# A change to a kernel

A Trainium2 kernel in raw Bass. Each change is traced through the code before it is run; then its result is given, and at the end why.

## The inputs

The reference program's inputs, by name, type and shape:

~~~text
x: float32 [6250, 256]
src: int32 [100000]
dst: int32 [100000]
edge_type_16: int32 [100000]
L0_gnn_relvectors: float32 [16, 256]
L0_gnn_w_ih: float32 [768, 256]
L0_gnn_w_hh: float32 [768, 256]
L0_gnn_b_ih: float32 [768]
L0_gnn_b_hh: float32 [768]
L0_ffn_sW1: float32 [256, 256]
L0_ffn_sb1: float32 [256]
L0_ffn_sW2: float32 [256, 128]
L0_ffn_sb2: float32 [128]
L0_ffn_sW3: float32 [128, 256]
L0_ffn_sb3: float32 [256]
L0_ffn_eW1: float32 [4, 256, 128]
L0_ffn_eb1: float32 [4, 128]
L0_ffn_eW2: float32 [4, 128, 64]
L0_ffn_eb2: float32 [4, 64]
L0_ffn_eW3: float32 [4, 64, 256]
L0_ffn_eb3: float32 [4, 256]
L0_ffn_gW: float32 [256, 4]
L0_ffn_gb: float32 [4]
L1_gnn_W: float32 [256, 256]
L1_gnn_b: float32 [256]
L1_ffn_Wr: float32 [256, 8]
L1_ffn_br: float32 [8]
L1_ffn_ln_g: float32 [8, 256]
L1_ffn_ln_b: float32 [8, 256]
L1_ffn_W1: float32 [8, 256, 1024]
L1_ffn_b1: float32 [8, 1024]
L1_ffn_W2: float32 [8, 1024, 256]
L1_ffn_b2: float32 [8, 256]
~~~

## The kernel

This version passes the check below. Parts that the changes do not touch are left out, as marked.

~~~python
from contextlib import ExitStack
import concourse.bass as bass
from concourse import mybir
F32 = mybir.dt.float32
BF16 = mybir.dt.bfloat16
FR = mybir.dt.float32r
I32 = mybir.dt.int32
ALU = mybir.AluOpType
ACT = mybir.ActivationFunctionType
AX = mybir.AxisListType.X
ds = bass.ds
P = 128
# ... lines 13 to 18 left out
NPAD = NT * P
GW = 4
GROUPS = NT // GW
# ... lines 22 to 28 left out
PASS = BLOCKS + M
# ... lines 30 to 32 left out
BIG = float(1 << 20)
# ... lines 34 to 38 left out
E1 = 8
TT = 256
SUB = TT // P
CAP = NPAD + TT
YB = 4
ECOLS = CAP // P
LCOLS = E1 * ECOLS + SUB
TURN_CREDIT = 3
CREDIT = 1
LOOP = "the loop's bounds and the edge windows keep it inside"
def program(nc, a, out):
    assert NT == GROUPS * GW + 1 and EP * EJ * P >= NE and BLOCKS % M == 0 and PASS % M == 0
    def narrow(value, low, high):
        return nc.s_assert_within(value, low, high, skip_runtime_bounds_check_because=LOOP)
    with ExitStack() as ctx:
# ... lines 54 to 59 left out
        table1 = nc.dram_tensor("table1", (NPAD, PARTS * D), BF16).ap()
        table2 = nc.dram_tensor("table2", (NPAD, PARTS * D), BF16).ap()
        normal = nc.dram_tensor("normal", (NPAD, D), F32).ap()
        results = nc.dram_tensor("results", (2 * NPAD + TT, D), F32).ap()
# ... lines 64 to 74 left out
        lists = sb("lists", [1, 3 * E1 + 1], I32)
        ts_idx = sb("ts_idx", [P, GW, E1], F32)
        def x_cols(first, count):
            return x_res[:, ds(first * D, count * D)]
# ... lines 79 to 97 left out
        def settled(eng):
            eng.sem_inc(waits_passed, 1)
        def halves(w):
            return [(half, 2 * half, min(2, w - 2 * half)) for half in range((w + 1) // 2)]
        class Chain:
            def __init__(self, eng, name, per):
                self.eng, self.sem, self.per = eng, sem(name), per
            def begin(self, round_):
                base = round_ * self.per
                self.base, self.n = base if isinstance(base, int) else self.eng.snap(base), 0
            def link(self, instruction):
                self.n += 1
                instruction.then_inc(self.sem, 1)
                self.eng.wait_ge(self.sem, self.base + self.n)
            def end(self):
                assert self.n <= self.per, self.n
                if self.n < self.per:
                    self.eng.sem_inc(self.sem, self.per - self.n)
# ... lines 116 to 120 left out
        def ln_variance(dve, chain, var_ready, w, w0, stats_, mean_var_):
            settled(dve)
# ... lines 123 to 125 left out
            settled(dve)
# ... lines 127 to 145 left out
        Wr = sb("Wr", [P, C, E1], F32, graph)
        gcnT = sb("gcnT", [P, C, D], F32, graph)
        br = sb("br", [1, E1], F32, graph)
# ... lines 149 to 185 left out
        iw = [sb(f"iw{n}", [P, n_], I32, setup) for n, n_ in enumerate((P, NT, NT * EJ, EJ, GW * E1))]
# ... lines 187 to 213 left out
        def table1_groups(eng, stages):
            with eng.Fori(0, GROUPS // 2) as pair:
# ... lines 216 to 247 left out
        with nc.Block() as block:
            @block.sync
            def _(sp):
                sp.wait_ge(edges_clear, 1)
                full = NE // (EJ * P)
                left = NE - full * EJ * P
                for n, name in enumerate(("dst", "src", "edge_type_16")):
                    e = a[name]
                    sp.dma_start(edge_i[n][0:full, :],
                                 e[0:full * EJ * P].rearrange("(p c) -> p c", p=full)).then_inc(edges_loaded, 16)
                    sp.dma_start(edge_i[n][full:full + 1, 0:left],
                                 e[full * EJ * P:NE].rearrange("(p c) -> p c", p=1)).then_inc(edges_loaded, 16)
                sp.dma_start(x_res[:, 0:(NT - 1) * D].rearrange("p (t d) -> p t d", d=D),
                             a["x"][0:(NT - 1) * P, :].rearrange("(t p) d -> p t d", p=P)).then_inc(x_loaded, 16)
                sp.dma_start(x_res[0:N - (NT - 1) * P, (NT - 1) * D:NT * D],
                             a["x"][(NT - 1) * P:N, :]).then_inc(x_tail_loaded, 16)
                sp.sem_inc(s_left, CREDIT + 1)
                sp.wait_ge(lohi_ready, 2)
                sp.dma_start(free_after[:, :], free_i[0:NT, :]).then_inc(free_stored, 16)
                def store(g, w, buffers):
                    part_ = buffers[5]
                    sp.wait_ge(s_lo, TURN_CREDIT + 2 * g + (2 if w > 1 else 1))
                    sp.dma_start(table1[ds(g * W, w * P), :].rearrange("(t p) d -> p t d", p=P),
                                 part_[:, 0:w, :]).then_inc(s_out, 16)
                    sp.wait_ge(s_out, 16 * g + 16)
                    sp.sem_inc(s_left, 1)
                table1_groups(sp, lambda g, w, buffers: [lambda: store(g, w, buffers)])
                sp.wait_ge(free_stored, 16)
            @block.gpsimd
            def _(pool):
# ... lines 278 to 281 left out
                nc.gpsimd.iota(iw[4][:, :], pattern=[[0, GW], [1, E1]], base=0, channel_multiplier=0).then_inc(iotas, 1)
# ... lines 283 to 295 left out
            def _(act):
                n = 0
                def load(dst, src):
                    nonlocal n
                    n += 1
                    act.dma_start(dst, src, allow_slow_non_contiguous=True).then_inc(loads_done, 16)
# ... lines 302 to 326 left out
                weights["loads"] = n
                def stages(g, w, buffers):
                    _, mean_var_, stdev_, _, h4_, part_, rest_ = buffers
                    def high():
                        for half, lo, k in halves(w):
                            act.wait_ge(s_h, g + 1)
                            act.wait_ge(s_left, g + CREDIT)
# ... lines 334 to 347 left out
                for dst, blocks in ((wihT, 6), (whhT, 6)):
                    for c in range(C):
                        for j0 in range(0, blocks, 4):
# ... lines 351 to 353 left out
                            nc.scalar.activation(dst[0][:, c, j0 * P:(j0 + k) * P], bank[(turned - 1) % 6][:, 0:k * P],
                                                 ACT.Copy).then_inc(raw_high, 1)
                act.wait_ge(consts_ready, 4)
                act.sem_inc(s_mid, TURN_CREDIT)
                act.sem_inc(s_lo, TURN_CREDIT)
# ... lines 359 to 361 left out
            def _(dve):
                chain = Chain(dve, "setup_chain", 96)
                chain.begin(0)
# ... lines 365 to 375 left out
                nc.vector.tensor_copy(ts_idx[:, :, :], iw[4][:, :].rearrange("p (t j) -> p t j", j=E1))
# ... lines 377 to 391 left out
                chain.link(nc.vector.scalar_tensor_tensor(ov2[0:EP], wlow[0:EP], float(P), low, ALU.add, ALU.is_gt))
# ... lines 393 to 399 left out
                for n in range(3):
                    dst = (dstT, srcT, typeT)[n]
                    c0 = 0 if n == 1 else U
                    view = dst[:, c0:c0 + CHUNKS].rearrange("p (k j) -> p j k", j=EJ)
# ... lines 404 to 418 left out
                first, last, seen, bump, nth, top, spare_a, spare_b = (tables[:, k, :] for k in range(8))
# ... lines 420 to 432 left out
                chain.link(nc.vector.scalar_tensor_tensor(spare_b, upto[0:1, 0:NT], float(SPAN), last, ALU.mult, ALU.add))
# ... lines 434 to 439 left out
                chain.link(nc.vector.tensor_tensor(bump, first, seen, ALU.is_lt))
                chain.link(nc.vector.tensor_copy(nth, bump))
                nth = scan(nth, spare_b, ALU.add)
                chain.link(nc.vector.scalar_tensor_tensor(top, nth, float(PASS), last, ALU.mult, ALU.add))
                chain.link(nc.vector.tensor_scalar(top[:, 0:1], top[:, 0:1], 0.0, None, ALU.max))
                top = scan(top, first, ALU.max)
                chain.link(nc.vector.tensor_scalar(last, nth, float(PASS), 1.0, ALU.mult, ALU.subtract))
                chain.link(nc.vector.tensor_tensor(last, last, bump, ALU.mult))
                chain.link(nc.vector.tensor_tensor(top[:, 0:NT - 1], top[:, 0:NT - 1], last[:, 1:NT], ALU.max))
                chain.link(nc.vector.tensor_scalar(top[:, NT - 1:NT], nth[:, NT - 1:NT], float(PASS), float(BLOCKS - 1),
# ... lines 450 to 457 left out
                chain.link(nc.vector.tensor_scalar(last, nth, -float(PASS), 1.0, ALU.mult, ALU.add))
                nc.vector.tensor_tensor(windows[:, 2 * NT + 1:3 * NT], last[:, 1:NT], top[:, 0:NT - 1], ALU.add)
                chain.link(nc.vector.tensor_scalar(early[:, :], windows[:, NT:2 * NT], float(MH), None, ALU.min))
                nc.vector.memset(at_block[0:NT, 1, :], 1.0)
                chain.link(nc.vector.tensor_tensor(nth, nth, bump, ALU.subtract))
                chain.link(nc.vector.scalar_tensor_tensor(bump[:, 1:NT], nth[:, 1:NT], -float(PASS), top[:, 0:NT - 1],
# ... lines 464 to 470 left out
                nc.vector.tensor_scalar(at_block[0:NT, 0, :], upto[0:NT, :], float(M), col[0:NT, 0:1],
# ... lines 472 to 476 left out
                def columns(first):
                    return ident[0:G_ROWS, first:first + E0].unsqueeze(2).to_broadcast([G_ROWS, E0, 64])
# ... lines 479 to 482 left out
                dve.wait_ge(loads_done, 16 * weights["loads"])
# ... lines 484 to 491 left out
                for dst, blocks in ((wihT, 6), (whhT, 6)):
                    for c in range(C):
                        for j0 in range(0, blocks, 4):
# ... lines 495 to 498 left out
                            nc.vector.tensor_tensor(dst[1][:, c, o], bank[(turned - 1) % 6][:, 0:k * P],
                                                    dst[0][:, c, o].bitcast(F32), ALU.subtract).then_inc(raw_copied, 1)
# ... lines 501 to 509 left out
                def stages(g, w, buffers):
                    stats_, mean_var_, stdev_, rstd_, h4_, part_, rest_ = buffers
                    def variance():
                        variance_chain.begin(g)
                        ln_variance(dve, variance_chain, s_var, w, g * GW, stats_, mean_var_)
                    def normalise():
                        rstd_chain.begin(g)
                        ln_rstd_(dve, rstd_chain, s_std, g, w, stdev_, rstd_)
                        nc.vector.tensor_copy(ln_mean[:, ds(g * GW, w)], mean_var_[:, 0:w, 0])
                        nc.vector.tensor_copy(ln_rstd[:, ds(g * GW, w)], rstd_[:, 0:w])
# ... lines 520 to 536 left out
            def _(pe):
# ... lines 538 to 567 left out
                pe.wait_ge(loads_done, 16 * weights["loads"])
# ... lines 569 to 592 left out
        def window_first(eng, t):
            return eng.value_load(windows[0:1, ds(t, 1)], min_val=0, max_val=NT * PASS)
        def ring(eng, n, blocks):
            return narrow(eng.snap((n % blocks) * U), 0, (blocks - 1) * U)
        def pool_chunks(pool, q):
            count = pool.value_load(passes[0:1, 0:1], min_val=1, max_val=NT)
            with pool.Fori(0, count) as p:
                pool.dma_start(frees[:, :], free_after[ds(p, 1), :]).then_inc(q.frees, 16)
                pool.wait_ge(q.frees, p * 16 + 16)
                settled(pool)
                def ready(i, blocks):
                    pool.wait_ge(q.landed[i % M], p * (BLOCKS // M * 16 * U) + (i // M + 1) * (16 * U))
                    pool.sem_inc(q.rows_ready, blocks)
                for i in range(BLOCKS):
                    pool.wait_ge(q.used, pool.value_load(frees[0:1, i:i + 1], min_val=1, max_val=NT * (PASS + 1) + MH))
                    settled(pool)
# ... lines 609 to 613 left out
                    if i > 0:
                        ready(i - 1, 1)
                ready(BLOCKS - 1, 1 + PASS - BLOCKS)
        def dve_onehots(dve, q, t, late):
            if late:
                blocks = dve.value_load(windows[0:1, ds(t + NT, 1)], min_val=1, max_val=PASS + 1)
                with dve.If(blocks > MH):
                    dve_onehots_of(dve, q, t, MH, blocks)
            else:
                dve_onehots_of(dve, q, t, 0, dve.value_load(early[0:1, ds(t, 1)], min_val=1, max_val=MH))
        def dve_onehots_of(dve, q, t, j0, j1):
            before = dve.snap(window_first(dve, t) + t)
            first = dve.value_load(windows[0:1, ds(t + 2 * NT, 1)], min_val=0, max_val=PASS)
            base = tbase[:, ds(t, 1)]
            def block_onehots(j):
                n = dve.snap(before + j)
                k = narrow(dve.snap((first + j) * U), 0, KCOLS - U)
                slot = ring(dve, n, MH)
                dve.wait_ge(q.used, n + 1)
                last = nc.vector.scalar_tensor_tensor(
                    onehot[:, ds(slot, U), :], iota_row[:, :].unsqueeze(1).to_broadcast([P, U, P]), base,
                    dstT[:, ds(k, U)].unsqueeze(2).to_broadcast([P, U, P]), ALU.add, ALU.is_equal)
                if q.with_types:
                    last = nc.vector.tensor_tensor(
                        typehot[:, ds(slot, U), :], iota_row[:, 0:RELS].unsqueeze(1).to_broadcast([P, U, RELS]),
                        typeT[:, ds(k, U)].unsqueeze(2).to_broadcast([P, U, RELS]), ALU.is_equal)
                last.then_inc(q.hot, 1)
            with dve.Fori(j0, j1) as j:
                block_onehots(j)
        def pe_window(pe, q, t, acc):
            first = window_first(pe, t)
            blocks = pe.value_load(windows[0:1, ds(t + NT, 1)], min_val=1, max_val=PASS + 1)
# ... lines 646 to 648 left out
            with pe.Fori(0, blocks) as j:
                m = pe.snap(first + j)
                n = pe.snap(m + t)
                slot, hot_slot = ring(pe, m, M), ring(pe, n, MH)
                row0 = narrow(pe.snap(slot * (PARTS * D)), 0, (M - 1) * U * PARTS * D)
                hot0 = narrow(pe.snap(hot_slot * P), 0, (MH - 1) * U * P)
                type0 = narrow(pe.snap(hot_slot * RELS), 0, (MH - 1) * U * RELS) if q.with_types else None
                pe.wait_ge(q.hot, n + 1)
                pe.wait_ge(q.rows_ready, m + 1)
                for s in range(U):
                    hot = hots[:, ds(hot0 + s * P, P)]
                    for part_ in range(PARTS):
                        last = nc.tensor.matmul(acc[:, 0:D], hot, ring_rows[:, ds(row0 + (s * PARTS + part_) * D, D)],
                                                start=False, stop=False, skip_group_check=True)
                    if q.with_types:
                        last = nc.tensor.matmul(acc[:, D:width], hot, types[:, ds(type0 + s * RELS, RELS)],
# ... lines 665 to 676 left out
        def router_buffers(name, where):
            f = {k: sb(f"{name}_{k}", [P, GW, E1], F32, where) for k in ("lg", "ex", "p", "c", "eq1", "eq2", "p2")}
# ... lines 679 to 726 left out
        def pe_d1(pe, g, w):
# ... lines 728 to 746 left out
            def products(acc, o, terms, begin, end, waits=()):
                steps = [(w_half, m_half, k) for w_, m_ in terms
                         for w_half, m_half in ((w_[0], m_[0]), (w_[1], m_[0]), (w_[0], m_[1])) for k in range(C)]
                for at, (w_half, m_half, k) in enumerate(steps):
# ... lines 751 to 753 left out
                    last = nc.tensor.matmul(acc, w_half[:, k, o:o + P], m_half[:, k, 0:n],
                                            start=begin and at == 0, stop=end and at == len(steps) - 1)
# ... lines 756 to 778 left out
        def turn(g, w, b0, b1, ready, done, pe):
            pe.wait_ge(S[ready], g + 1)
# ... lines 781 to 814 left out
        def pe_d4(pe, g, w):
# ... lines 816 to 826 left out
            def l3(half_of, j, weight, begin, end):
                for half, lo, k in halves(w):
                    for i in range(lo, lo + k):
                        last = nc.tensor.matmul(bank[3 + half][:, (i - lo) * D:(i - lo + 1) * D],
                                                half_of[:, j, i * P:(i + 1) * P], weight, start=begin and i == lo,
# ... lines 832 to 910 left out
        def act_d5(act, g, w):
# ... lines 912 to 916 left out
            for half, lo, k in halves(w):
                act.wait_ge(S["r1_done"], CREDIT + 2 * g + half + 1)
# ... lines 919 to 924 left out
            act.wait_ge(S["lo_done"], CREDIT + 2 * g + 2)
            act.dma_start(table2[ds(first_window(g) * P, w * P), :].rearrange("(t p) d -> p t d", p=P),
                          part[:, 0:w, :]).then_inc(S["table2_out"], 16)
        def normalised(dve, g, w):
            dve.wait_ge(S["hT_ps"], g)
            for i in range(w):
                t = first_window(g) + i
                last = nc.vector.tensor_scalar(h4_in[:, i, :], x_cols(t, 1), ln_mean[:, ds(t, 1)], ln_rstd[:, ds(t, 1)],
# ... lines 933 to 940 left out
        def dve_d1(dve, chain, g, w):
            n = w * P
            chain.begin(g)
# ... lines 944 to 947 left out
            nc.vector.reciprocal(inv_deg[:, ds(first_window(g), w)], deg[:, 0:w])
# ... lines 949 to 964 left out
        def dve_d2(dve, chain, g, w):
# ... lines 966 to 971 left out
            if not (isinstance(g, int) and g == 0):
                dve.wait_ge(S["hi_done"], CREDIT + 2 * g)
            ln_apply(first_window(g), w).then_inc(S["h1_ready"], 1)
        def dve_d3(dve, chain, g, w):
# ... lines 976 to 995 left out
            dve.sem_inc(S["gates_ready"], 1)
# ... lines 997 to 1015 left out
        def dve_d5(dve, chain, g, w):
            if not (isinstance(g, int) and g == GROUPS):
                normalised(dve, g + 1, GW)
            for half, lo, k in halves(w):
                dve.wait_ge(S["hi_done"], CREDIT + 2 * g + half + 1)
                dve.wait_ge(S["lo_done"], CREDIT + 2 * g)
# ... lines 1022 to 1037 left out
        def run_graph(gather, steps, eng):
# ... lines 1039 to 1043 left out
            with eng.Fori(2, GROUPS + 1) as g:
# ... lines 1045 to 1050 left out
        def dve_gather(dve, q, evacuate):
            def gather(g, i):
# ... lines 1053 to 1058 left out
                else:
                    with dve.If(t + 1 < NT):
                        dve_onehots(dve, q, narrow(t + 1, 0, NT - 1), False)
                evacuate(dve, g, i)
            return gather
        with nc.Block() as block:
# ... lines 1065 to 1068 left out
            def _(pe):
                pe.sem_inc(q1.used, MH)
# ... lines 1071 to 1073 left out
            def _(act):
                act.sem_inc(S["hi_done"], CREDIT)
                act.sem_inc(S["lo_done"], CREDIT)
                act.dma_start(spare[:, 0:1], zeros[:, 0:1], allow_slow_non_contiguous=True).then_inc(S["table2_out"], 16)
                run_graph(lambda g, i: None,
                          [lambda g, w, f=f: f(act, g, w) for f in (act_d1, act_d2, act_d3, act_d4, act_d5)], act)
                act.wait_ge(S["table2_out"], 16 * (GROUPS + 2))
            @block.vector
            def _(dve):
                chain = Chain(dve, "layer0_chain", 64)
                dve.sem_inc(S["r1_done"], CREDIT)
                for at in (G_ONE, G_AGAIN + E0):
                    nc.vector.memset(gate_rows[:, :, at:at + 1].bitcast(F32), 1.0)
                normalised(dve, 0, 1)
                run_graph(dve_gather(dve, q1, evacuate1),
                          [lambda g, w, f=f: f(dve, chain, g, w) for f in (dve_d1, dve_d2, dve_d3, dve_d4, dve_d5)], dve)
        layer0.close()
        ffn = ctx.enter_context(ExitStack())
        W1 = sb("W1", [P, C, H], F32, ffn)
        W2 = sb("W2", [P, HC, D], F32, ffn)
        W1_high, W1_low = ([sb(f"W1_{n}0", [P, C, H], FR, ffn)] for n in ("high", "low"))
        W2_high, W2_low = ([sb(f"W2_{n}0", [P, HC, D], FR, ffn)] for n in ("high", "low"))
        b2 = [sb(f"b2_{b}", [P, D], F32, ffn) for b in range(2)]
        b1 = [sb(f"b1_{b}", [P, HC], F32, ffn) for b in range(2)]
        lng = [sb(f"lng_{b}", [P, 2 * C], F32, ffn) for b in range(2)]
        names = ("raw_loaded small_loaded first_raw_loaded first_small_loaded high_ready weights_ready b2_known xs_loaded xs_turned ys_clear rows_known xe_high "
                 "xe_ready g1_ps gelu_done hid_high hid_ready y_ps y_ready y_out expert_done").split()
        X = {n: sem("x_" + n) for n in names}
        SMALL = 4
        def expert_loads(b, e):
            raw = ((W1[:, :, :], a["L1_ffn_W1"][ds(e, 1), :, :].rearrange("a (c p) h -> p (a c) h", p=P)),
                   (W2[:, :, :], a["L1_ffn_W2"][ds(e, 1), :, :].rearrange("a (c p) h -> p (a c) h", p=P)))
            small = ((b1[b][:, :], a["L1_ffn_b1"][ds(e, 1), :].rearrange("a (c p) -> p (a c)", p=P)),
                     (b2[b][:, :], a["L1_ffn_b2"][ds(e, 1), :].to_broadcast([P, D])),
                     (lng[b][:, 0:C], a["L1_ffn_ln_g"][ds(e, 1), :].rearrange("a (c p) -> p (a c)", p=P)),
                     (lng[b][:, C:2 * C], a["L1_ffn_ln_b"][ds(e, 1), :].rearrange("a (c p) -> p (a c)", p=P)))
            assert len(small) == SMALL
# ... lines 1111 to 1121 stand in the diff
            nc.scalar.activation(W2_high[b][:, :, :], W2[:, :, :], ACT.Copy).then_inc(X["high_ready"], 1)
        def dve_split(dve, b, e):
# ... lines 1124 to 1130 stand in the diff
        layer1 = ctx.enter_context(ExitStack())
        rows, onehot, spare, stats, mean_var, stdev, rstd = layer_buffers(1, layer1)
        f1 = router_buffers("f1", layer1)
        xnT = sb("xnT", [P, C, W], F32, layer1)
        sums4 = sb("sums4", [P, GW, D], F32, layer1)
        sumsT = sb("sumsT", [P, C, W], F32, layer1)
        gcn_b = sb("gcn_b", [P, D], F32, layer1)
        filled = sb("filled", [P, NT], F32, layer1)
        chosen = sb("chosen", [P, GW, E1], F32, layer1)
        rank = sb("rank", [P, GW, E1], F32, layer1)
        total = sb("total", [P, GW, E1], F32, layer1)
        region = sb("region", [P, E1], F32, layer1)
        count = sb("count", [P, E1], F32, layer1)
        pos_f = sb("pos_f", [P, GW, 2], F32, layer1)
        pos = sb("pos", [P, 2 * GW], I32, layer1)
        high = sb("high", [P, 2 * GW], I32, layer1)
        high_f = sb("high_f", [P, 2 * GW], F32, layer1)
        low_f = sb("low_f", [P, 2 * GW], F32, layer1)
        place_f = sb("place_f", [P, NT * 2], F32, layer1)
        xn = sb("xn", [P, GW, D], F32, layer1)
        iota_cols = sb("iota_cols", [P, LCOLS], F32, layer1)
        spare_to = sb("spare_to", [P, LCOLS], F32, layer1)
        lowhot = sb("lowhot", [P, 2 * GW, P], F32, layer1)
        highhot = sb("highhot", [P, 2 * GW, LCOLS - SUB], F32, layer1)
        q2 = Gather("g2", table2, False)
        names = ("gcn_b_loaded filled_ready sumsT_ps sumsT_sb gcn_ps var std xn_ready xnT_ps xnT_sb logit_ps lg_ready ex_ready chosen_ready rank_ps "
                 "cols_ready spares_ready xn_out lists_hot listed").split()
        R = {n: sem("r_" + n) for n in names}
        def pe_e0(pe, g, w):
            pe.wait_ge(q2.evacuated, first_window(g) + w)
            for c in range(C):
# ... lines 1162 to 1173 left out
        def pe_e1(pe, g, w):
# ... lines 1175 to 1182 left out
            for i in range(w):
                o = slice(i * E1, (i + 1) * E1)
# ... lines 1185 to 1190 left out
        def pe_e2(pe, g, w):
            flat = chosen[:, 0:w, :].rearrange("p t e -> p (t e)")
            pe.wait_ge(R["chosen_ready"], g + 1)
            nc.tensor.matmul(bank[2][:, W // 4:W // 4 + w * E1], ustrict[:, :], flat, start=True, stop=True)
            nc.tensor.matmul(bank[2][:, W // 2:W // 2 + w * E1], ones[:, :], flat, start=True, stop=True).then_inc(R["rank_ps"], 1)
        def pe_e3(pe, g, w):
            first, last_ = isinstance(g, int) and g == 0, isinstance(g, int) and g == GROUPS
            for k in range(2 * w):
                pe.wait_ge(R["lists_hot"], first_window(g) * 2 + k + 1)
                nc.tensor.matmul(bank[3][:, 0:LCOLS - SUB], lowhot[:, k, :], highhot[:, k, :],
                                 start=first and k == 0, stop=last_ and k == 2 * w - 1,
# ... lines 1202 to 1208 left out
        def act_e1(act, g, w):
# ... lines 1210 to 1214 left out
            act.dma_start(normal[ds(first_window(g) * P, w * P), :].rearrange("(t p) d -> p t d", p=P),
# ... lines 1216 to 1218 left out
        def dve_e1(dve, chain, g, w):
            if isinstance(g, int) and g == 0:
                dve_split(dve, 0, 0)
            chain.begin(g)
# ... lines 1223 to 1225 left out
            for i in range(w):
                t = first_window(g) + i
                last = nc.vector.scalar_tensor_tensor(x_cols(t, 1), gcn_b[:, :], filled[:, ds(t, 1)], x_cols(t, 1),
# ... lines 1229 to 1240 left out
        def dve_e2(dve, chain, g, w):
            dve.wait_ge(R["logit_ps"], g + 1)
            router_logits(f1, chain, bank[2][:, 0:w * E1], w, E1).then_inc(R["lg_ready"], 1)
            dve.wait_ge(R["ex_ready"], g + 1)
            router_choice(f1, chain, w, E1)
# ... lines 1246 to 1248 left out
            wts = row_wt[:, ds(first_window(g) * 2, w * 2)].rearrange("p (t s) -> p t s", s=2)
# ... lines 1250 to 1253 left out
        def dve_e3(dve, chain, g, w):
            eq = [f1[k][:, 0:w, :] for k in ("eq1", "eq2")]
            dve.wait_ge(R["rank_ps"], g + 1)
            nc.vector.tensor_copy(rank[:, 0:w, :], bank[2][:, W // 4:W // 4 + w * E1].rearrange("p (t e) -> p t e", e=E1))
            chain.link(nc.vector.tensor_copy(total[:, 0:w, :], bank[2][:, W // 2:W // 2 + w * E1].rearrange("p (t e) -> p t e", e=E1)))
# ... lines 1259 to 1269 left out
            chain.link(nc.vector.scalar_tensor_tensor(low_f[:, 0:2 * w], high_f[:, 0:2 * w], -float(P), flat,
                                                      ALU.mult, ALU.add))
            if isinstance(g, int) and g == 0:
                dve.wait_ge(R["cols_ready"], 2)
            else:
                dve.wait_ge(R["listed"], first_window(g) * 2)
            for k in range(2 * w):
                nc.vector.tensor_scalar(lowhot[:, k, :], iota_row[:, :], low_f[:, k:k + 1], None, ALU.is_equal)
                nc.vector.tensor_scalar(highhot[:, k, :], iota_cols[:, 0:LCOLS - SUB], high_f[:, k:k + 1],
                                        place_f[:, ds(first_window(g) * 2 + k, 1)], ALU.is_equal,
                                        ALU.mult).then_inc(R["lists_hot"], 1)
            chain.end()
        def evacuate2(dve, g, i):
            t = first_window(g) + i
            acc = BANKS2[i] if not (isinstance(t, int) and t == 0) else BANKS2[GW - 1]
            dve.wait_ge(q2.done, t + 1)
            if not (isinstance(g, int) and g == 0):
                dve.wait_ge(R["sumsT_ps"], g)
            nc.vector.tensor_scalar(sums4[:, i, :], acc[:, 0:D], inv_deg[:, ds(t, 1)], None,
                                    ALU.mult).then_inc(q2.evacuated, 1)
        with nc.Block() as block:
            @block.gpsimd
            def _(pool):
                nc.gpsimd.iota(from_list[:, :], pattern=[[1, LCOLS]], base=0,
                               channel_multiplier=0).then_inc(R["cols_ready"], 1)
                nc.gpsimd.iota(to_list[:, :], pattern=[[0, LCOLS // SUB], [1, SUB]], base=2 * NPAD + 1,
                               channel_multiplier=SUB).then_inc(R["spares_ready"], 1)
                pool_chunks(pool, q2)
            @block.tensor
            def _(pe):
                pe.sem_inc(q2.used, MH)
                steps = [lambda g, w: pe_e0(pe, g, w), lambda g, w: pe_e1(pe, g, w), lambda g, w: pe_e2(pe, g, w), lambda g, w: pe_e3(pe, g, w), nothing]
                run_graph(lambda g, i: pe_windows(pe, q2, g, i, BANKS2), steps, pe)
            @block.scalar
# ... lines 1304 to 1310 stand in the diff
                act.wait_ge(R["xn_out"], 16 * (GROUPS + 1))
            @block.vector
            def _(dve):
                start = Chain(dve, "count_chain", 32)
                start.begin(0)
                nc.vector.tensor_scalar(filled[:, :], inv_deg[:, :], -1.0, 1.0, ALU.mult,
                                        ALU.add).then_inc(R["filled_ready"], 1)
                start.link(nc.vector.tensor_scalar(region[:, :], ts_idx[:, 0, :], float(CAP), None, ALU.mult))
                start.link(nc.vector.tensor_copy(count[:, :], region[:, :]))
                dve.wait_ge(R["cols_ready"], 1)
                dve.wait_ge(R["spares_ready"], 1)
                nc.vector.tensor_copy(iota_cols[:, :], from_list[:, :])
                nc.vector.tensor_copy(place_f[:, :], place[:, :]).then_inc(R["cols_ready"], 1)
                start.link(nc.vector.tensor_copy(spare_to[:, :], to_list[:, :]))
                chain = Chain(dve, "layer1_chain", 64)
                run_graph(dve_gather(dve, q2, evacuate2),
                          [lambda g, w, f=f: f(dve, chain, g, w) for f in (dve_e1, dve_e2, dve_e3)] + [nothing, nothing], dve)
                listed = bank[3][:, 0:LCOLS - SUB]
                all_, empty = slice(0, LCOLS - SUB), slice(LCOLS - SUB, LCOLS)
                dve.wait_ge(R["listed"], 2 * NT)
                nc.vector.tensor_scalar(to_list[:, empty], spare_to[:, empty], 1.0, None, ALU.subtract)
                nc.vector.memset(from_list[:, empty], 0)
                start.link(nc.vector.tensor_scalar(from_list[:, all_], listed, 1.0, 0.0, ALU.subtract, ALU.max))
                nc.vector.tensor_single_scalar(from_list[:, all_], from_list[:, all_], 1, ALU.arith_shift_right)
                start.link(nc.vector.scalar_tensor_tensor(spare_to[:, all_], listed, 0.0, spare_to[:, all_],
                                                          ALU.is_equal, ALU.mult))
                nc.vector.scalar_tensor_tensor(to_list[:, all_], listed, 1.0, spare_to[:, all_],
# ... lines 1338 to 1344 stand in the diff
                    start.link(nc.vector.tensor_tensor(lists[0:1, 2 * E1 + e + 1:2 * E1 + e + 2],
                                                       lists[0:1, 2 * E1 + e:2 * E1 + e + 1],
                                                       lists[0:1, E1 + e:E1 + e + 1], ALU.add))
        layer1.close()
        for halves_, name, shape in ((W1_high, "W1_high1", [P, C, H]), (W1_low, "W1_low1", [P, C, H]),
                                     (W2_high, "W2_high1", [P, HC, D]), (W2_low, "W2_low1", [P, HC, D])):
            halves_.append(sb(name, shape, FR, ffn))
        xs = sb("xs", [P, SUB, D], F32, ffn)
        ys = sb("ys", [P, SUB, D], F32, ffn)
        rows_of, to_new, to_mid, to_old = (sb(name, [P, SUB], I32, ffn) for name in
                                           ("rows_of", "to_new", "to_mid", "to_old"))
        xe = sb("xe", [P, C, TT], F32, ffn)
        xe_high, xe_low = (sb(f"xe_{n}", [P, C, TT], FR, ffn) for n in ("high", "low"))
        hid = sb("hid", [P, HC, TT], F32, ffn)
# ... lines 1359 to 1380 stand in the diff
            else:
                with eng.If(pair < E1 // 2 - 1):
                    step()
# ... lines 1384 to 1397 stand in the diff
                shift = Chain(pool, "to_chain", 3)
                shift.begin(0)
                nc.gpsimd.tensor_copy(to_new[:, :], to_list[:, LCOLS - SUB:LCOLS])
                shift.link(nc.gpsimd.tensor_copy(to_mid[:, :], to_list[:, LCOLS - SUB:LCOLS]))
                shift.end()
                pool.wait_ge(X["ys_clear"], 1)
                def shift_to(n, at):
                    shift.begin(n + 1)
                    pool.wait_ge(X["y_ready"], n * SUB + 1)
                    settled(pool)
                    for newer, older in ((to_mid[:, :], to_old), (to_new[:, :], to_mid), (to_list[:, at], to_new)):
                        shift.link(nc.gpsimd.tensor_copy(older[:, :], newer))
                        settled(pool)
                def load(n, at):
                    pool.wait_ge(X["xs_turned"], n + CREDIT)
                    settled(pool)
                    nc.gpsimd.tensor_copy(rows_of[:, :], from_list[:, at]).then_inc(X["rows_known"], 1)
                    pool.wait_ge(X["rows_known"], n + 1)
                    settled(pool)
                    for s in range(SUB):
                        nc.gpsimd.indirect_dma_start(
                            out=xs[:, s, :], out_offset=None, in_=normal,
                            in_offset=bass.IndirectOffsetOnAxis(rows_of[:, s:s + 1], axis=0)).then_inc(X["xs_loaded"], 16)
                def store(n):
                    for s in range(SUB):
                        pool.wait_ge(X["y_ready"], n * SUB + s + 1)
                        settled(pool)
                        nc.gpsimd.indirect_dma_start(
                            out=results, out_offset=bass.IndirectOffsetOnAxis(to_old[:, s:s + 1], axis=0),
                            in_=ys[:, s, :], in_offset=None).then_inc(X["y_out"], 16)
                def tile(b, e, j, n):
                    at = ds(narrow(pool.snap(e * ECOLS + j * SUB), 0, LCOLS - SUB), SUB)
# ... lines 1430 to 1432 left out
                expert_tiles(pool, tile)
# ... lines 1434 to 1443 left out
            def _(pe):
                def turn_tile(n):
                    pe.wait_ge(X["xs_loaded"], n * (16 * SUB) + 16 * SUB)
                    for c in range(C):
                        for s in range(SUB):
                            o = c * TT + s * P
# ... lines 1450 to 1456 left out
                    nc.tensor.matmul(acc, w_high, m_low, start=False, stop=False)
                    return nc.tensor.matmul(acc, w_low, m_high, start=False, stop=stop)
                def tile(b, e, j, n):
                    pe.wait_ge(X["xe_ready"], n + 1)
                    for hc in range(HC):
                        if hc % 2 == 0:
                            pe.wait_ge(X["gelu_done"], n * HC + hc + 2)
                        o = (hc % 2) * TT
                        for c in range(C):
                            block_ = slice(hc * P, (hc + 1) * P)
                            last = halves_product(bank[1 + hc // 2][:, o:o + TT],
                                                  (W1_high[b][:, c, block_], W1_low[b][:, c, block_]),
                                                  (xe_high[:, c, :], xe_low[:, c, :]), c == 0, c == C - 1)
                        if hc % 2 == 1:
                            last.then_inc(X["g1_ps"], 1)
                    turn_tile(n + 1)
                    pe.wait_ge(X["y_ready"], n * SUB + 2 * SUB)
                    for hc in range(HC):
                        if hc % 2 == 0:
                            pe.wait_ge(X["hid_ready"], n * PAIRS + hc // 2 + 1)
                        for s in range(SUB):
                            tokens = slice(s * P, (s + 1) * P)
                            last = halves_product(bank[5 + s][:, 0:D], (hid_high[:, hc, tokens], hid_low[:, hc, tokens]),
                                                  (W2_high[b][:, hc, :], W2_low[b][:, hc, :]), hc == 0, hc == HC - 1)
                    last.then_inc(X["y_ps"], 1)
                def expert_end(b, e, pair):
                    nc.tensor.matmul(bank[7][:, 0:P], zeros[:, 0:P], zeros[:, 0:P], start=True,
                                     stop=True).then_inc(X["expert_done"], 1)
                for s in range(SUB):
                    last = nc.tensor.matmul(bank[5 + s][:, 0:D], zeros[:, 0:P], zeros[:, 0:D], start=True, stop=True)
                last.then_inc(X["y_ps"], 1)
# ... lines 1488 to 1494 stand in the diff
                def tile(b, e, j, n):
                    for pair in range(PAIRS):
                        act.wait_ge(X["g1_ps"], n * PAIRS + pair + 1)
                        for hc in (2 * pair, 2 * pair + 1):
                            o = (hc % 2) * TT
                            nc.scalar.activation(hid[:, hc, :], bank[1 + pair][:, o:o + TT], ACT.Gelu,
                                                 bias=b1[b][:, hc:hc + 1]).then_inc(X["gelu_done"], 1)
# ... lines 1502 to 1508 stand in the diff
                def results_out(n):
                    dve.wait_ge(X["y_ps"], n + 1)
                    dve.wait_ge(X["y_out"], n * (16 * SUB) + 16 * SUB)
                    dve.wait_ge(X["b2_known"], n + 1)
                    for s in range(SUB):
                        nc.vector.tensor_tensor(ys[:, s, :], bank[5 + s][:, 0:D], b2_of_tile[:, :],
                                                ALU.add).then_inc(X["y_ready"], 1)
                def tile(b, e, j, n):
                    dve.wait_ge(X["xs_turned"], CREDIT + n + 1)
                    for c in range(C):
                        last = nc.vector.tensor_scalar(xe[:, c, :], bank[0][:, c * TT:(c + 1) * TT], lng[b][:, c:c + 1],
                                                       lng[b][:, C + c:C + c + 1], ALU.mult, ALU.add)
                    last.then_inc(X["xe_high"], 1)
                    dve.wait_ge(X["xe_high"], 2 * n + 1)
                    nc.vector.tensor_copy(xe_high[:, :, :], xe[:, :, :]).then_inc(X["xe_high"], 1)
                    dve.wait_ge(X["xe_high"], 2 * n + 2)
                    nc.vector.tensor_tensor(xe_low[:, :, :], xe[:, :, :], xe_high[:, :, :].bitcast(F32),
                                            ALU.subtract).then_inc(X["xe_ready"], 1)
                    results_out(n)
                    dve.wait_ge(X["y_ready"], n * SUB + 2 * SUB)
                    nc.vector.tensor_copy(b2_of_tile[:, :], b2[b][:, :]).then_inc(X["b2_known"], 1)
                    for pair in range(PAIRS):
                        dve.wait_ge(X["hid_high"], n * PAIRS + pair + 1)
                        both = slice(2 * pair, 2 * pair + 2)
                        nc.vector.tensor_tensor(hid_low[:, both, :], hid[:, both, :], hid_high[:, both, :].bitcast(F32),
# ... lines 1534 to 1540 stand in the diff
        ffn.close()
        comb = ctx.enter_context(ExitStack())
        y = [sb(f"y{b}", [P, GW, 2 * D], F32, comb) for b in range(YB)]
        y_landed = [sem(f"y_landed{b}") for b in range(YB)]
        c_half, c_used, c_out = (sem("c_" + n) for n in ("half", "used", "out"))
        def all_groups(eng, body):
            with eng.Fori(0, GROUPS // YB) as round_:
                for b in range(YB):
                    body(round_ * YB + b, b, round_, GW)
            body(GROUPS, 0, GROUPS // YB, 1)
        assert GROUPS % YB == 0
        with nc.Block() as block:
            @block.scalar
            def _(act):
                def load(g, b, pair, w):
                    act.wait_ge(c_used, g * GW + GW)
                    act.dma_start(y[b][:, 0:w, :],
                                  results[ds(g * (2 * W), w * 2 * P), :].rearrange("(t p s) d -> p t (s d)", p=P, s=2)
                                  ).then_inc(y_landed[b], 16)
                all_groups(act, load)
            @block.vector
            def _(dve):
                dve.sem_inc(c_used, YB * GW)
                def group(g, b, pair, w):
                    dve.wait_ge(y_landed[b], pair * 16 + 16)
                    for s in range(2):
                        for i in range(w):
                            t = g * GW + i
                            if s == 1 and i == 0:
                                dve.wait_ge(c_half, g + 1)
                            last = nc.vector.scalar_tensor_tensor(
                                x_cols(t, 1), y[b][:, i, s * D:(s + 1) * D], row_wt[:, ds(t * 2 + s, 1)], x_cols(t, 1),
# ... lines 1573 to 1579 left out
            def _(sp):
                with sp.Fori(0, GROUPS) as g:
                    sp.wait_ge(c_used, g * GW + (YB + 1) * GW)
                    sp.dma_start(out[ds(g * W, W), :].rearrange("(t p) d -> p t d", p=P),
                                 x_cols(g * GW, GW).rearrange("p (t d) -> p t d", d=D)).then_inc(c_out, 16)
                sp.wait_ge(c_used, NT + YB * GW)
                sp.dma_start(out[GROUPS * W:N, :], x_res[0:N - GROUPS * W, (NT - 1) * D:NT * D]).then_inc(c_out, 16)
                sp.wait_ge(c_out, 16 * (GROUPS + 1))
_INS = ["x", "src", "dst", "edge_type_16", "L0_gnn_relvectors", "L0_gnn_w_ih", "L0_gnn_w_hh", "L0_gnn_b_ih",
# ... lines 1589 to 1607 left out
~~~

## The check

Each version is built for the chip and then run in the instruction-level simulator with its race detector on. The run must end, and the outputs must be finite and agree with the reference within bounds. A version can fail by a data race, a semaphore race, a deadlock, NaN or inf, wrong values, a read of memory that it has not written, or a refusal by the build. The simulator fills memory that was never written with NaN and refuses most reads of bytes that still belong to an earlier tile.

## Change 1, to the kernel above

~~~diff
--- before.py
+++ after.py
@@ -1111,11 +1111,16 @@
             return raw, small
         def first_expert(e):
             return "first_" if isinstance(e, int) and e == 0 else ""
-        def load_expert(eng, b, e):
-            raw, small = expert_loads(b, e)
-            for loads, name in ((raw, "raw_loaded"), (small, "small_loaded")):
-                for dst, src in loads:
-                    eng.dma_start(dst, src, allow_slow_non_contiguous=True).then_inc(X[first_expert(e) + name], 16)
+        def load_raw(eng, e):
+            for dst, src in expert_loads(0, e)[0]:
+                eng.dma_start(dst, src, allow_slow_non_contiguous=True).then_inc(X[first_expert(e) + "raw_loaded"], 16)
+        def load_small(eng, b, e):
+            for dst, src in expert_loads(b, e)[1]:
+                eng.dma_start(dst, src, allow_slow_non_contiguous=True).then_inc(X[first_expert(e) + "small_loaded"], 16)
+        def small_loaded(eng, e):
+            eng.wait_ge(X["first_small_loaded"], 16 * SMALL)
+            if not first_expert(e):
+                eng.wait_ge(X["small_loaded"], e * (16 * SMALL))
         def act_split(act, b, e):
             act.wait_ge(X[first_expert(e) + "raw_loaded"], e * 32 if not first_expert(e) else 32)
             nc.scalar.activation(W1_high[b][:, :, :], W1[:, :, :], ACT.Copy).then_inc(X["high_ready"], 1)
@@ -1124,7 +1129,6 @@
             dve.wait_ge(X["high_ready"], e * 2 + 1)
             nc.vector.tensor_tensor(W1_low[b][:, :, :], W1[:, :, :], W1_high[b][:, :, :].bitcast(F32),
                                     ALU.subtract).then_inc(X["weights_ready"], 1)
-            dve.wait_ge(X[first_expert(e) + "small_loaded"], e * (16 * SMALL) if not first_expert(e) else 16 * SMALL)
             dve.wait_ge(X["high_ready"], e * 2 + 2)
             nc.vector.tensor_tensor(W2_low[b][:, :, :], W2[:, :, :], W2_high[b][:, :, :].bitcast(F32),
                                     ALU.subtract).then_inc(X["weights_ready"], 1)
@@ -1304,7 +1308,8 @@
             def _(act):
                 act.dma_start(gcn_b[:, :], a["L1_gnn_b"].rearrange("(j p) -> j p", j=1).to_broadcast([P, D]),
                               allow_slow_non_contiguous=True).then_inc(R["gcn_b_loaded"], 16)
-                load_expert(act, 0, 0)
+                load_raw(act, 0)
+                load_small(act, 0, 0)
                 act_split(act, 0, 0)
                 run_graph(lambda g, i: None, [lambda g, w: act_e0(act, g, w), lambda g, w: act_e1(act, g, w),
                                               nothing, nothing, nothing], act)
@@ -1338,7 +1343,7 @@
                                                ALU.subtract, ALU.add)
                 rows_i, tiles_i = lists[0:1, 0:E1], lists[0:1, E1:2 * E1]
                 start.link(nc.vector.tensor_tensor(rows_i, count[0:1, :], region[0:1, :], ALU.subtract))
-                start.link(nc.vector.tensor_scalar(tiles_i, rows_i, float(TT - 1), float(TT), ALU.add, ALU.max))
+                start.link(nc.vector.tensor_scalar(tiles_i, rows_i, float(TT - 1), float(2 * TT), ALU.add, ALU.max))
                 start.link(nc.vector.tensor_single_scalar(tiles_i, tiles_i, TT.bit_length() - 1, ALU.arith_shift_right))
                 start.link(nc.vector.memset(lists[0:1, 2 * E1:2 * E1 + 1], 0))
                 for e in range(E1):
@@ -1359,22 +1364,33 @@
         hid_high, hid_low = (sb(f"hid_{n}", [P, HC, TT], FR, ffn) for n in ("high", "low"))
         b2_of_tile = sb("b2_of_tile", [P, D], F32, ffn)
         PAIRS = HC // 2
-        def expert_tiles(eng, body, before_expert=None, after_expert=None):
+        def expert_tiles(eng, body, before_expert=None, after_first_tile=None, after_expert=None):
             with eng.Fori(0, E1 // 2) as pair:
                 for b in range(2):
                     e = pair * 2 + b
                     if before_expert:
                         before_expert(b, e, pair)
-                    tiles = eng.value_load(lists[0:1, ds(e + E1, 1)], min_val=1, max_val=NPAD // TT + 1)
+                    tiles = eng.value_load(lists[0:1, ds(e + E1, 1)], min_val=2, max_val=NPAD // TT + 1)
                     first = eng.value_load(lists[0:1, ds(e + 2 * E1, 1)], min_val=0, max_val=E1 * (NPAD // TT + 1))
-                    with eng.Fori(0, tiles) as j:
+                    begin = 0
+                    if after_first_tile:
+                        body(b, e, 0, first)
+                        after_first_tile(b, e, pair)
+                        begin = 1
+                    with eng.Fori(begin, tiles) as j:
                         body(b, e, j, eng.snap(first + j))
                     if after_expert:
                         after_expert(b, e, pair)
         def all_tiles(eng):
-            return eng.value_load(lists[0:1, 3 * E1:3 * E1 + 1], min_val=E1, max_val=E1 * (NPAD // TT + 1))
+            return eng.value_load(lists[0:1, 3 * E1:3 * E1 + 1], min_val=2 * E1, max_val=E1 * (NPAD // TT + 1))
         def weights_ready(eng):
             return lambda b, e, pair: eng.wait_ge(X["weights_ready"], e * 2 + 2)
+        def expert_ready(eng):
+            def ready(b, e, pair):
+                eng.wait_ge(X["weights_ready"], e * 2 + 2)
+                eng.wait_ge(X["first_small_loaded"], 16 * SMALL)
+                eng.wait_ge(X["small_loaded"], e * (16 * SMALL) + CREDIT)
+            return ready
         def unless_last(eng, b, pair, step):
             if b == 0:
                 step()
@@ -1384,14 +1400,20 @@
         with nc.Block() as block:
             @block.sync
             def _(sp):
+                sp.sem_inc(X["small_loaded"], CREDIT)
+                load_raw(sp, 1)
                 with sp.Fori(0, E1 // 2) as pair:
                     for b in range(2):
                         e = pair * 2 + b
-                        sp.wait_ge(X["weights_ready"], e * 2 + 2)
-                        settled(sp)
                         sp.wait_ge(X["expert_done"], e + CREDIT)
                         settled(sp)
-                        unless_last(sp, b, pair, lambda: load_expert(sp, 1 - b, narrow(e + 1, 1, E1 - 1)))
+                        def next_small():
+                            sp.wait_ge(X["weights_ready"], e * 2 + 4)
+                            settled(sp)
+                            load_small(sp, 1 - b, narrow(e + 1, 1, E1 - 1))
+                        unless_last(sp, b, pair, next_small)
+                        with sp.If(pair < E1 // 2 - 1):
+                            load_raw(sp, narrow(e + 2, 2, E1 - 1))
             @block.gpsimd
             def _(pool):
                 nc.gpsimd.memset(ys[:, :, :], 0.0).then_inc(X["ys_clear"], 1)
@@ -1488,7 +1510,7 @@
                 pe.sem_inc(X["xs_turned"], CREDIT)
                 pe.sem_inc(X["expert_done"], CREDIT)
                 turn_tile(0)
-                expert_tiles(pe, tile, weights_ready(pe), expert_end)
+                expert_tiles(pe, tile, weights_ready(pe), None, expert_end)
             @block.scalar
             def _(act):
                 act.sem_inc(X["gelu_done"], HC)
@@ -1502,7 +1524,7 @@
                         act.wait_ge(X["gelu_done"], n * HC + HC + 2 * pair + 2)
                         both = slice(2 * pair, 2 * pair + 2)
                         nc.scalar.activation(hid_high[:, both, :], hid[:, both, :], ACT.Copy).then_inc(X["hid_high"], 1)
-                expert_tiles(act, tile, weights_ready(act), lambda b, e, pair: unless_last(
+                expert_tiles(act, tile, expert_ready(act), lambda b, e, pair: unless_last(
                     act, b, pair, lambda: act_split(act, 1 - b, e + 1)))
             @block.vector
             def _(dve):
@@ -1534,7 +1556,7 @@
                                                 ALU.subtract).then_inc(X["hid_ready"], 1)
                 dve.sem_inc(X["y_ready"], SUB)
                 nc.vector.memset(b2_of_tile[:, :], 0.0).then_inc(X["b2_known"], 1)
-                expert_tiles(dve, tile, weights_ready(dve), lambda b, e, pair: unless_last(
+                expert_tiles(dve, tile, expert_ready(dve), lambda b, e, pair: unless_last(
                     dve, b, pair, lambda: dve_split(dve, 1 - b, e + 1)))
                 n = all_tiles(dve)
                 results_out(n)
~~~

### Trace

1. The hunks, in order.
 - `load_expert` becomes `load_raw` (single `W1`, `W2`, 2 DMAs, 32) and `load_small` (`b1`, `b2`, `lng` of buffer b, 4 DMAs, 64). A helper `small_loaded` is added.
 - `dve_split` loses its wait on small loads.
 - Layer 1's ACT calls both loads for expert 0.
 - `tiles_i` gets a floor of `2 * TT`.
 - `expert_tiles` gains `after_first_tile`, which peels tile 0. Its lower bound on `tiles` becomes 2, and that of `all_tiles` becomes `2 * E1`. `expert_ready` is new.
 - SP adds `CREDIT` to `small_loaded`, loads raw expert 1 at once, then loads small e+1 and raw e+2 in each trip.
 - PE passes `None` for the new argument. ACT and DVE use `expert_ready` and split after the first tile instead of after the last.

2. Raw buffers, first trips. `load_raw(sp, 1)` has no wait before it. Can it overwrite `W1` while expert 0 is still being split? `act_split(act, 0, 0)` and `dve_split(dve, 0, 0)` run inside the layer 1 `nc.Block()`, while SP's load is in the next Block. The kernel already depends on that boundary: `nc.gpsimd.memset(ys[:, :, :], 0.0)` opens the same Block unguarded over space freed by `layer1.close()`. Expert 1's raw load takes `raw_loaded` to 32, and `act_split` for e=1 waits for `e * 32` = 32. The numbers agree.

3. Raw buffers, later trips. In trip e, SP waits `weights_ready` ≥ 2e+4 before it loads raw e+2.
 - At e=0 that is 4: two subtractions for expert 0 and two for expert 1.
 - The second subtraction of expert 1 follows `high_ready` ≥ 4, so both ACT reads of the raw buffers are over, and the subtractions are the DVE reads.
 - At e=3 the wait is 10, which is experts 0 to 4, and the load is expert 5.
 - At e=5, pair=2, raw 7 is loaded.
 - At e=6 and e=7, pair=3, `sp.If(pair < E1 // 2 - 1)` skips the load.
 For b=1 the wait sits inside `unless_last`'s If, whose condition is the same as that of the raw load. The raw load therefore never runs without its wait.

4. The split targets. Previously the raw load waited for `expert_done`, and that held off the writes to `W1_high[1 - b]`. Raw e+1 is now loaded in trip e−1, after only expert e−2 is done. Does `act_split(act, 1 - b, e + 1)` overwrite weights PE still reads for expert e−1?
 - ACT reaches the split after `tile(b, e, 0, first)`, which waits `g1_ps` ≥ n*PAIRS + PAIRS for n = first.
 - Those increments sit on PE matmuls issued after every matmul of tile n−1, the last tile of expert e−1, including its `W2` products.
 - The Trainium skill's TensorE page states that matmuls start and complete in program order, so those reads are over.
 - At e=1, the split into buffer 0 for expert 2 follows the first `g1` products of expert 1, hence all of expert 0.
 The peeled tile does the work of the lost wait.

5. `dve_split` writes `W1_low[1 - b]` and `W2_low[1 - b]`. DVE has finished its own tile 0 of e, which waited for `hid_high`, which ACT raised after `g1_ps`. It then waits for `high_ready` of e+1. PE's reads for e−1 are behind it too. PE reads the new weights only after `weights_ready` ≥ 2(e+1)+2, and the last such increment follows both ACT copies.

6. Small buffers. In trip e, SP writes `b1[1-b]`, `b2[1-b]`, `lng[1-b]`, last read by expert e−1.
 - `expert_done` ≥ e+1 means expert e−1 has ended on PE: PE supplies the credit of 1 and then one per expert.
 - The final `y` products waited for `hid_ready`, which came after the gelu reads of `b1`; the `lng` reads preceded `xe_ready`.
 - The `b2` copy raised `b2_known`, which DVE waits for in `results_out` of e's first tile, before the split that raises `weights_ready` to 2e+4.
 All three readers are closed.

7. Readers of the small buffers. With the wait gone from `dve_split`, who guards tile 0? `expert_ready` on both ACT and DVE waits `first_small_loaded` ≥ 64 and `small_loaded` ≥ 64e+1. PE reads none of the small buffers and keeps `weights_ready`.
 - e=0: `small_loaded` ≥ 1, met by SP's credit.
 - e=1: 65, which is 1 plus four DMAs.
 - e=7: 449, from seven loads.
 Can partial increments of a later load fill an earlier wait? Load e+1 starts after `weights_ready` ≥ 2e+4, which follows both engines' waits for e, so the count stands at exactly 64e+1 until then.

8. The credit itself is odd: `sp.sem_inc(X["small_loaded"], CREDIT)` puts 1 on a semaphore that DMAs then raise. The skill's DMA page asks for a dedicated semaphore that is zero at first DMA use and is waited on in multiples of 16. The printed code elsewhere earns such a credit with a dummy DMA, as for `table2_out`. Does it break anything in value? Thresholds are 64e+1 against totals of 64e+1, and the one `sem_inc` precedes every DMA in SP's program order. No wait can pass early. Whether the build objects to the mixture is not shown by any printed line, so this stays a residual risk.

9. Deadlock.
 - SP trip 0: `expert_done` ≥ 1 is PE's credit; `weights_ready` ≥ 4 needs ACT and DVE to finish tile 0 and split expert 1. That needs raw 1, already issued.
 - Tile 0 needs nothing further from SP, since `small_loaded` ≥ 1 is met.
 - Trip e: the split of e+1 needs raw e+1, issued in trip e−1 after the split of e and the end of e−2, both in the past.
 - PE, in tile 1 of e, may stall on `gelu_done` while ACT splits, but the split waits only for raw data.
 - Last trip: `expert_done` ≥ 8, no load, no later wait.
 No cycle appears.

10. Two-tile floor. For rows = 0, `max(255, 512)` is 512, and shifted by 8 it gives 2. For rows = 300, 555 gives 2; for rows = 600, 855 gives 3. The peeled body uses n=`first`, then `Fori(1, tiles)` makes at least one trip. PE and Pool run `Fori(0, tiles)`, so the tile counts and n agree across engines. `ECOLS` is NPAD/P + 2, at least 4 columns, so j=1 stays in the expert's region. Empty slots have `from_list` clamped to 0, a valid row of `normal`, and `to_list` in the spare rows.

11. Do two consecutive empty tiles race on the spare rows of `results`? `results_out(n)` waits `y_out` ≥ 32n+32 before raising the `y_ready` that store n+1 needs. The stores are ordered.

12. Operands and names. `tiles_i` keeps the same op with another immediate. No buffer is added. `small_loaded` the function is unused. `after_first_tile` is passed by position, and PE's `None` keeps `expert_end` last. In e+2, `narrow` sits inside the guarding If.

13. Weighing. The riskiest new access is the early write into `W1_high[1 - b]`, closed by `act.wait_ge(X["g1_ps"], n * PAIRS + pair + 1)` in the peeled tile. The remaining doubt is the 1-credit on a DMA semaphore, which would show as a semaphore complaint or a refusal. The forecast is that the version passes.

Verdict before the run: it passes the check (chance of passing: 69 in 100).

### Result

The version passed the check.

## Why change 1 passed

A near version failed with a semaphore race:

~~~text
SemaphoreRace: SP (I-19161) increments semaphore 194:x_small_loaded from 65 to 81 and is not ordered after Activation (I-22207)'s wait for it >= 65, which can be met by SP (I-19121) (incremented it to 17), SP (I-19126) (incremented it to 33), SP (I-19127) (incremented it to 49), SP (I-19128) (incremented it to 65) and also by SP (I-19126) (incremented it to 33), SP (I-19127) (incremented it to 49), SP (I-19128) (incremented it to 65) and this update: on hardware the wait may pass after either.
~~~

From that version to this one:

~~~diff
--- before.py
+++ after.py
@@ -1408,10 +1408,10 @@
                         sp.wait_ge(X["expert_done"], e + CREDIT)
                         settled(sp)
-                        unless_last(sp, b, pair, lambda: load_small(sp, 1 - b, narrow(e + 1, 1, E1 - 1)))
-                        sp.wait_ge(X["weights_ready"], e * 2 + 2)
-                        settled(sp)
-                        with sp.If(pair < E1 // 2 - 1):
+                        def next_small():
                             sp.wait_ge(X["weights_ready"], e * 2 + 4)
                             settled(sp)
+                            load_small(sp, 1 - b, narrow(e + 1, 1, E1 - 1))
+                        unless_last(sp, b, pair, next_small)
+                        with sp.If(pair < E1 // 2 - 1):
                             load_raw(sp, narrow(e + 2, 2, E1 - 1))
             @block.gpsimd
~~~

The place most easily broken is the reuse of `x_small_loaded` for the next expert's loads. In `expert_ready`, ACT and DVE wait for `e * (16 * SMALL) + CREDIT`, which at e=1 is 65: the credit plus four DMAs. If SP starts expert 2's four DMAs ordered neither after those waits nor after the completions they count, early completions of the new load can make up a count that old ones still owe.

The near version did this. It called `load_small` directly after `sp.wait_ge(X["expert_done"], e + CREDIT)`. At e=1 that needs 2, which means only that PE has finished expert 0; ACT may not yet have reached its wait. The message names exactly this: SP's 65 to 81 against ACT's wait for 65.

Here `next_small` first runs `sp.wait_ge(X["weights_ready"], e * 2 + 4)`. At e=1 that is 6, reached only when DVE has made expert 2's second subtraction. DVE does so after its own `expert_ready(1)`, and after `high_ready`, which ACT raises after its `expert_ready(1)`. Both waits are therefore past.

The deciding rule comes from the message, and the skill's DMA page agrees: an intermediate count does not say which DMA's data has landed.

The trace in hindsight. The forecast was right. Step 7 decided it: it asked whether a later load's increments could fill an earlier wait and closed that with `weights_ready` ≥ 2e+4, the very wait the near version lacked before `load_small`. Recounted: 64 × 7 + 1 = 449, and 65 at e=1.

One detail of step 9 is false: PE in tile 1 of e cannot stall on `gelu_done` while ACT splits. With the credit of HC its waits there count only tile 0's gelus, all done before the split; PE can stall on `xe_ready` in tile 1 instead. The absence of a cycle stands, since the split waits only for raw data.

Step 2 rests on the ordering at a Block boundary, which no printed line states. Step 8's doubt over a credit of 1 on a DMA semaphore is settled for the build and the simulator; the near version carried that credit too, since its first DMA reached 17. The DMA page's rule of zero at first use remains open for the chip, not run there.

To carry over. When a load is moved earlier and its DMAs share one counting semaphore across iterations, check that its issuer waits on something that follows every waiter's wait for the previous count, directly or through a chain of signals, or on the previous load's own completions; a completion that does not follow those waits, such as PE's end of the expert before here, is not enough.
